# A change to a kernel

A Trainium2 kernel in raw Bass. Each change is traced through the code before it is run; then its result is given, and at the end why.

## The inputs

From the reference program:

~~~python
kernel_name = 'mk_dlrm_tower_d1_rec_r8_758a94'
~~~

The reference program's inputs, by name, type and shape:

~~~text
dense_ctx: float32 [2048, 16]
ids: int32 [2048, 40]
tbl_0: float32 [1000, 64]
tbl_1: float32 [1250, 64]
tbl_2: float32 [1000, 64]
tbl_3: float32 [12500, 64]
tbl_4: float32 [12500, 64]
tbl_5: float32 [1000, 64]
tbl_6: float32 [1000, 64]
tbl_7: float32 [1000, 64]
tbl_8: float32 [12500, 64]
tbl_9: float32 [12500, 64]
tbl_10: float32 [1000, 64]
tbl_11: float32 [125000, 64]
tbl_12: float32 [1250, 64]
tbl_13: float32 [125000, 64]
tbl_14: float32 [1000, 64]
tbl_15: float32 [1250, 64]
tbl_16: float32 [1250, 64]
tbl_17: float32 [1250, 64]
tbl_18: float32 [125000, 64]
tbl_19: float32 [12500, 64]
tbl_20: float32 [1000, 64]
tbl_21: float32 [12500, 64]
tbl_22: float32 [1250, 64]
tbl_23: float32 [1000, 64]
tbl_24: float32 [1000, 64]
tbl_25: float32 [12500, 64]
tbl_26: float32 [1000, 64]
tbl_27: float32 [1000, 64]
tbl_28: float32 [1000, 64]
tbl_29: float32 [12500, 64]
tbl_30: float32 [1000, 64]
tbl_31: float32 [1000, 64]
tbl_32: float32 [1000, 64]
tbl_33: float32 [1000, 64]
tbl_34: float32 [1000, 64]
tbl_35: float32 [1000, 64]
tbl_36: float32 [1000, 64]
tbl_37: float32 [1250, 64]
tbl_38: float32 [1250, 64]
tbl_39: float32 [1000, 64]
W_top1: float32 [796, 512]
b_top1: float32 [512]
W_top2: float32 [512, 256]
b_top2: float32 [256]
W_top3: float32 [256, 1]
L0_rec_W: float32 [780, 64, 64]
~~~

## The kernel

This version passes the check below. Parts that the changes do not touch are left out, as marked.

~~~python
from contextlib import ExitStack
import concourse.bass as bass
import numpy as np
from concourse import mybir
ALU = mybir.AluOpType
ACT = mybir.ActivationFunctionType
AX = mybir.AxisListType
F32 = mybir.dt.float32
I32 = mybir.dt.int32
P = 128
FIELDS, DIM = 40, 64
DUOS = FIELDS // 2
QUADS = DUOS // 4
BLOCK = 512
SUBS = BLOCK // P
NB = 4
H1, H2 = 512, 256
M1, M2 = H1 // P, H2 // P
MOVED = [0, 3, 4, 6, 7]
FOLD = 2 * 8
GROUP = 4
HALF = GROUP // 2
X_SLOTS = 24
ROW_SLOTS = 12
WF_SLOTS, WR_SLOTS = 4, 2
U_SLOTS = 3
FPROD_SLOTS = 10
Z_SPARE = 2
RPROD_SLOTS = {"V": 2, "A": 2, "P": 2}
SUM_LAG = 3
HOT = 4
HOT_PARTS = 125
HOT_FIELDS = [2 * (DUOS - 1 - n) + par for n in range(HOT) for par in range(2)]
TABLE_ROWS = {32: 1000, 33: 1000, 34: 1000, 35: 1000, 36: 1000, 37: 1250, 38: 1250, 39: 1000}
HOT_SPLIT = [TABLE_ROWS[f] // HOT_PARTS for f in HOT_FIELDS]
HOT_AT = [DIM * sum(HOT_SPLIT[:i]) for i in range(len(HOT_SPLIT) + 1)]
HOT_STEPS = [(2 * n + par, c) for n in range(HOT) for c in range(max(HOT_SPLIT[2 * n:2 * n + 2]))
             for par in range(2) if c < HOT_SPLIT[2 * n + par]]
HOT_END = [max(i for i, (h, _) in enumerate(HOT_STEPS) if h // 2 == n) + 1 for n in range(HOT)]
HOT_SLOTS = 14
# ... lines 41 to 47 left out
STANDING = standing_units()
CHUNKS_R = [(q, k) for q in range(QUADS) for k in range(MOVED[q])]
MOVING = [("R", c, s) for c in range(len(CHUNKS_R)) for s in range(SUBS)]
NF, NR = len(STANDING), len(MOVING)
NC = len(CHUNKS_R)
GROUPS = NF // GROUP
NT = 2 * NF
Z_TILES = 64
K_GROUPS = Z_TILES // (2 * GROUP)
ZF = -(-NT // Z_TILES)
Z_LAST = NT - Z_TILES * (ZF - 1)
R_PAIRS = NC * FOLD
ZR = -(-R_PAIRS // P)
ZK = ZF + ZR
DENSE = 16
DENSE_CHUNK, DENSE_ROW = (ZF - 1, 96) if Z_LAST <= 48 else (ZK - 1, R_PAIRS % P)
# ... lines 64 to 68 left out
def z_strips(k):
    return 3 if k == ZF - 1 == DENSE_CHUNK else 4
# ... lines 71 to 79 left out
    kind, n, k = STANDING[f]
# ... lines 81 to 91 left out
    for f, (kind, _, _) in enumerate(STANDING):
# ... lines 93 to 122 left out
UNIT_COST, SUMS_COST, TURN_COST, LAYER_COST = 9, 38, 8, 33
GATHER_COST, GATHER_DELAY, FOLD_COST = 50, 30, 32
FIRST_GATHER = 45
HOT_READY, HOT_COST = 80, 75
LEAD = 5
V_EACH = [1, 0, 0, 0]
A_MOST = 2
MLP_GAP = 8
BREAK = 3
P_SHARE = [0.0, 0.2, 0.2, 0.3]
def tail_of(b):
    return ([("zr", b, c) for c in range(ZR)] + [("l1", b, m) for m in range(M1)] +
            [("l2", b, m) for m in range(M2)] + [("l3", b, 0)])
def plan():
    order, pool, owner, units = [], [], {}, []
    t, pool_t = 0, FIRST_GATHER
    arrived, free_row = {}, {}
    turned, gathered, handed = 0, 2 * HOT, 0
    arrived.update({v: HOT_READY for v in range(HOT)})
    left_in_quad = {}
    mlp = []
    unit_at = {}
    last_use = {}
    for b in range(NB):
        for n in range(DUOS):
            uses = [("F", f) for f, (_, m, k) in enumerate(STANDING) if n in (m, k)]
            uses += [("R", r) for r, (_, c, _) in enumerate(MOVING) if CHUNKS_R[c][1] == n]
            last_use[b, n] = uses
    done = {(b, kind): 0 for b in range(NB) for kind in "FR"}
    def x_free(v):
        if v < X_SLOTS:
            return True
        b, n = divmod(v - X_SLOTS, DUOS)
        return all(i < done[b, kind] for kind, i in last_use[b, n])
    def rows_free(v):
        if v < ROW_SLOTS:
            return True
        b, n = divmod(v - ROW_SLOTS, DUOS)
        if v - ROW_SLOTS >= turned:
            return False
        last = max([r for r, (_, c, _) in enumerate(MOVING) if CHUNKS_R[c][0] == n // 4], default=-1)
        return done[b, "R"] > last
    def advance():
        nonlocal pool_t, gathered, handed
        while True:
            if handed < len(units) - 3 and units[handed][1] != "R":
                handed += 1
            elif handed < len(units) - 3 and owner.get(handed) != "P" and handed in owner:
                handed += 1
            elif handed < len(units) - 3 and owner.get(handed) == "P":
                pool.append(("sum", handed, 0))
                pool_t = max(pool_t, t) + FOLD_COST
                handed += 1
            elif gathered < 2 * DUOS * NB and rows_free(gathered // 2) and pool_t <= t + GATHER_COST:
                if gathered // 2 >= ROW_SLOTS:
                    pool_t = max(pool_t, t - UNIT_COST)
                pool.append(("gather", gathered // 2, gathered % 2))
                pool_t += GATHER_COST
                arrived[gathered // 2] = pool_t + GATHER_DELAY
                gathered += 1
            else:
                return
    def turn():
        nonlocal t, turned
        order.append(("duo", *divmod(turned, DUOS)))
        t += HOT_COST if turned < HOT else TURN_COST
        turned += 1
    def deal(rest, b):
        to_a = 0
        for i, w in enumerate(rest):
            dealt[b] += P_SHARE[b]
            if dealt[b] >= 1:
                owner[w] = "P"
                dealt[b] -= 1
            elif to_a < A_MOST and (i + 1) * A_MOST >= (to_a + 1) * len(rest) or len(rest) <= A_MOST:
                owner[w] = "A"
                to_a += 1
            else:
                owner[w] = "V"
    dealt = [0.0] * NB
    def may_turn(by):
        advance()
        return turned < DUOS * NB and turned in arrived and gathered >= 2 * turned + 2 and (
            arrived[turned] <= by) and x_free(turned)
    sums = []
    window, next_step, since = [], 0, 0
    for b in range(NB):
        f = r = 0
        while f < NF or r < NR:
            base = DUOS * b
            advance()
            ready_f = f < NF and base + STANDING[f][1] < turned
            ready_r = r < NR and base + CHUNKS_R[MOVING[r][1]][1] < turned and (
                arrived.get(base + 4 * CHUNKS_R[MOVING[r][1]][0] + 3, t + 1) <= t)
            ahead = min(f + 3, NF - 1)
            if f < NF and base + STANDING[ahead][1] >= turned and may_turn(t):
                turn()
                continue
            want_r = r < NR and r * (NF - 8) <= (f - 4) * NR
            if want_r and ready_r:
                kind = "R"
            elif ready_f:
                kind = "F"
            elif ready_r:
                kind = "R"
            else:
                while not may_turn(t):
                    t += 5
                turn()
                continue
            u = len(units)
            while sums and sums[0][0] <= u:
                _, sb, sg = sums.pop(0)
                for i, w in enumerate(reversed(window)):
                    if i < V_EACH[b]:
                        owner[w] = "V"
                deal([w for w in window if w not in owner], b)
                window = []
                advance()
                order.append(("sum", sb, sg))
                t += SUMS_COST
                if sb == b - 1 and sg == GROUPS - 1:
                    mlp = tail_of(b - 1)
                since = 0
            if since == BREAK:
                if mlp and len(units) >= next_step and turned > base + STANDING[min(f, NF - 1)][1] + 1:
                    what = mlp.pop(0)
                    order.append(what)
                    t += TURN_COST if what[0] == "zr" else LAYER_COST
                    next_step = len(units) + (0 if what[0] == "zr" else MLP_GAP)
                elif may_turn(t):
                    turn()
            if kind == "R":
                units.append((b, *MOVING[r]))
                r += 1
                window.append(u)
            else:
                units.append((b, *STANDING[f]))
                if f % GROUP == GROUP - 1:
                    sums.append((u + 1 + SUM_LAG, b, f // GROUP))
                f += 1
            done[b, "F"], done[b, "R"] = f, r
            order.append(("unit", b, u))
            t += UNIT_COST
            since += 1
    b = NB - 1
    deal(window, b)
    order += [("sum", *s[1:]) for s in sums]
    order += tail_of(b)
    units += [(NB, "", 0, 0)] * 3
    advance()
    del units[-3:]
    return order, pool, owner, units
ORDER, POOL, OWNER, ALL = plan()
F_UNITS = [u for u, (_, kind, _, _) in enumerate(ALL) if kind != "R"]
R_UNITS = [u for u, (_, kind, _, _) in enumerate(ALL) if kind == "R"]
F_AT = {u: f for f, u in enumerate(F_UNITS)}
R_AT = {u: r for r, u in enumerate(R_UNITS)}
SUMMED = {e: [u for u in R_UNITS if OWNER[u] == e] for e in "VAP"}
SUM_AT = {u: i for e in "VAP" for i, u in enumerate(SUMMED[e])}
TURN_AT = {ev: i for i, ev in enumerate(ev for ev in ORDER if ev[0] in ("duo", "zr", "l1", "l2", "l3"))}
def last_use(b, n):
    return max(u for u, (c, kind, m, k) in enumerate(ALL)
               if c == b and (n == CHUNKS_R[m][1] if kind == "R" else n in (m, k)))
LAST_USE = {(b, n): last_use(b, n) for b in range(NB) for n in range(DUOS)}
def last_rows_use(b, q):
    return max([u for u in R_UNITS if ALL[u][0] == b and CHUNKS_R[ALL[u][2]][0] == q], default=None)
ROWS_USE = {(b, q): last_rows_use(b, q) for b in range(NB) for q in range(QUADS)}
def act_pieces():
    out, due = {}, []
    for u in range(len(ALL)):
        if u and OWNER.get(u - 1) == "A":
            due += [(u - 1, j) for j in range(0, FOLD, 2)]
        now = 3
        if OWNER.get(u) == "A":
            now = max(now, sum(SUM_AT[w] <= SUM_AT[u] - RPROD_SLOTS["A"] for w, _ in due))
        out[u] = due[:now]
        del due[:now]
    out[len(ALL) - 1] += due
    return out
ACT_PIECES = act_pieces()
def dlrm_tower(nc, dense_t, ids, first_ids, tables, mlp_w, w_standing, w_moving, out):
    first_tail = TURN_AT["l1", NB - 1, 0]
    with ExitStack() as ctx:
        def sb(name, shape, dt=F32):
            return ctx.enter_context(nc.sbuf_tensor(name, shape, dt))
        def psum(name, shape):
            return ctx.enter_context(nc.psum_tensor(name, shape, F32))
        def sem(name):
            return ctx.enter_context(nc.semaphore(name))
# ... lines 313 to 320 left out
        rprod = {e: sb(f"rprod_{e}", [P, RPROD_SLOTS[e], 2, 8 * DIM]) for e in "VAP"}
        zb = sb("zb", [P, SUBS, R_PAIRS])
        acts = sb("acts", [P, ZK + Z_SPARE + M1 + M2, BLOCK])
        mlp_sb = sb("mlp_sb", [P, W1_COLS + W2_COLS + M1 + M2 + M2])
        ident = sb("ident", [P, P])
# ... lines 326 to 331 left out
        hot = acts
# ... lines 333 to 352 left out
        rows_free = sem("rows_free")
# ... lines 354 to 357 left out
        turned = sem("turned")
# ... lines 359 to 361 left out
        r_sums = {e: sem(f"r_sums_{e}") for e in "VAP"}
# ... lines 363 to 370 left out
        def z_slot(b, k):
            return (ZF * b + k) % (ZF + Z_SPARE) if k < ZF else k + Z_SPARE
        def zb_free(engine, u):
            b, _, c, _ = ALL[u]
            if b:
                engine.wait_ge(turned, TURN_AT["zr", b - 1, FOLD * c // P] + 1)
        def products_of(u):
            e = OWNER[u]
            return rprod[e][:, SUM_AT[u] % RPROD_SLOTS[e]]
# ... lines 380 to 407 left out
        def _(pool):
# ... lines 409 to 432 left out
            def sum_over_d(u):
                _, _, c, s = ALL[u]
                i = SUM_AT[u]
                of = products_of(u).rearrange("p h (e d) -> p (h e) d", d=DIM)
                pool.wait_ge(prods_done, u + 1)
                width, step = DIM // 2, 0
                while width > 1:
                    if step:
                        pool.wait_ge(fold_step, 5 * i + step)
                    nc.gpsimd.tensor_tensor(of[:, :, 0:width], of[:, :, 0:width], of[:, :, width:2 * width],
                                            ALU.add).then_inc(fold_step, 1)
                    width, step = width // 2, step + 1
                pool.wait_ge(fold_step, 5 * i + step)
                zb_free(pool, u)
                nc.gpsimd.tensor_tensor(zb[:, s, FOLD * c:FOLD * (c + 1)].rearrange("p (a o) -> p a o", o=1),
                                        of[:, :, 0:1], of[:, :, 1:2], ALU.add).then_inc(r_sums["P"], 1)
# ... lines 449 to 455 left out
        def _(pe):
# ... lines 457 to 462 left out
            def duo(b, n):
                ev = ("duo", b, n)
                bank = bank_for(ev, TURN_AT[ev])
                v = DUOS * b + n
                if v < HOT:
                    for i in range(HOT_END[v - 1] if v else 0, HOT_END[v]):
                        h, c = HOT_STEPS[i]
                        if c == 0:
                            pe.wait_ge(hot_in[h], 2 * 16)
                        pe.wait_ge(hot_built, i + 1)
                        at = HOT_AT[h] + DIM * c
                        op = pe.matmul(bank[h % 2 * DIM:(h % 2 + 1) * DIM, :], tables_sb[:, at:at + DIM],
                                       hot[0:HOT_PARTS, i % HOT_SLOTS, :], start=(c == 0),
                                       stop=(c == HOT_SPLIT[h] - 1))
                        op.then_inc(turned if i + 1 == HOT_END[v] else hot_used, 1)
                    return
                pe.wait_ge(rows_in[v % ROW_SLOTS], 2 * 16 * SUBS * rows_turn(v))
                for s in range(SUBS):
                    op = pe.transpose(bank[:, s * P:(s + 1) * P], rows[:, v % ROW_SLOTS, s, :], ident[:])
                op.then_inc(turned, 1)
# ... lines 483 to 528 left out
            def turn_z(b, c):
# ... lines 530 to 536 left out
                for s in range(SUBS):
                    op = pe.transpose(bank[0:columns, s * P:(s + 1) * P], zb[:, s, c * P:c * P + columns], ident[:])
# ... lines 539 to 588 left out
        def _(dve):
# ... lines 590 to 594 left out
            def build(i):
                h, c = HOT_STEPS[i]
                if c == 0:
                    dve.wait_ge(hot_in[h], 2 * 16)
                if i >= HOT_SLOTS:
                    old = i - HOT_SLOTS
                    if old + 1 in HOT_END:
                        dve.wait_ge(turned, TURN_AT["duo", 0, HOT_END.index(old + 1)] + 1)
                    else:
                        dve.wait_ge(hot_used, old + 1 - sum(end <= old for end in HOT_END))
                split = sorted(set(HOT_SPLIT)).index(HOT_SPLIT[h])
                nc.vector.tensor_scalar(hot[0:HOT_PARTS, i % HOT_SLOTS, :], hot_ids[h][0:HOT_PARTS, :],
                                        row_of[0:HOT_PARTS, split, c:c + 1], None,
                                        ALU.is_equal).then_inc(hot_built, 1)
# ... lines 609 to 640 left out
            def sum_over_d(u):
                _, _, c, s = ALL[u]
                zb_free(dve, u)
                dve.wait_ge(prods_done, u + 1)
                nc.vector.tensor_reduce(zb[:, s, FOLD * c:FOLD * (c + 1)],
                                        products_of(u).rearrange("p h (e d) -> p (h e) d", d=DIM),
                                        AX.X, ALU.add).then_inc(r_sums["V"], 1)
            summed = 0
            for what, b, u in ORDER:
                if what == "unit":
                    if OWNER.get(u) == "V" and SUM_AT[u] - summed >= RPROD_SLOTS["V"]:
                        sum_over_d(SUMMED["V"][summed])
                        summed += 1
                    products(u)
                    done = u
                elif what == "duo" and b == 0 and u < HOT:
# ... lines 657 to 659 left out
                elif what in ("sum", "l1", "l2"):
                    while summed < len(SUMMED["V"]) and SUMMED["V"][summed] <= done:
                        sum_over_d(SUMMED["V"][summed])
                        summed += 1
            while summed < len(SUMMED["V"]):
                sum_over_d(SUMMED["V"][summed])
                summed += 1
        @block.scalar
        def _(act):
            def bank_of(ev):
                use = TURN_AT[ev]
                act.wait_ge(turned, use + 1)
                return turn_ps if use <= first_tail else u_ps[:, use - first_tail - 1, :]
# ... lines 673 to 675 left out
            def duo(b, n):
                bank = bank_of(("duo", b, n))
                v = DUOS * b + n
                if v >= X_SLOTS:
                    act.wait_ge(prods_done, LAST_USE[divmod(v - X_SLOTS, DUOS)] + 1)
                nc.scalar.copy(x[:, v % X_SLOTS, :], bank[:, :]).then_inc(turn_read, 1)
                if v == HOT - 1:
                    load_dense(0)
            def sum_over_d(u, first):
                _, _, c, s = ALL[u]
                if first == 0:
                    zb_free(act, u)
                    act.wait_ge(prods_done, u + 1)
                of = products_of(u).rearrange("p h (e d) -> p (h e) d", d=DIM)
                for j in range(first, first + 2):
                    op = nc.scalar.activation(of[:, j, :], of[:, j, :], ACT.Copy,
                                              accum_out=zb[:, s, FOLD * c + j:FOLD * c + j + 1])
                if first + 2 == FOLD:
                    op.then_inc(r_sums["A"], 1)
            def move_z(b, k):
                act.wait_ge(sums_done, 2 * (GROUPS * b + min(K_GROUPS * (k + 1), GROUPS)))
                n_rows = DENSE_ROW if k == DENSE_CHUNK else P
                if b and k == Z_SPARE:
                    act.wait_ge(turned, TURN_AT["l1", b - 1, M1 - 1] + 1)
                nc.scalar.copy(z_sb[0:n_rows, z_slot(b, k), :], z_ps[0:n_rows, :]).then_inc(z_read, 1)
            def move_zr(b, c):
                bank = bank_of(("zr", b, c))
                columns = min(P, R_PAIRS - P * c)
                nc.scalar.copy(z_sb[0:columns, z_slot(b, ZF + c), :], bank[0:columns, :]).then_inc(turn_read, 1)
            def layer(ev):
                what, b, m = ev
                bank = bank_of(ev)
                if what == "l1":
                    if m == 0 and b == 0:
                        act.wait_ge(mlp_in, 16)
                    if m == 0 and b:
                        act.wait_ge(y_out, 16 * b)
                    nc.scalar.activation(h1_sb[:, m, :], bank[:, :], ACT.Relu,
                                         bias=b1_sb[:, m:m + 1]).then_inc(turn_read, 1)
                    if m == M1 - 1 and b + 1 < NB:
                        load_dense(b + 1)
                elif what == "l2":
                    nc.scalar.activation(h2_sb[:, m, :], bank[:, :], ACT.Relu,
                                         bias=b2_sb[:, m:m + 1]).then_inc(turn_read, 1)
                else:
                    nc.scalar.copy(y_row, bank[0:1, :]).then_inc(turn_read, 1)
                    act.wait_ge(turn_read, TURN_AT[ev] + 1)
                    act.dma_start(out.rearrange("n o -> o n")[:, BLOCK * b:BLOCK * (b + 1)],
                                  y_row).then_inc(y_out, 16)
# ... lines 725 to 730 left out
            for ev in ORDER:
                what, b, n = ev
                if what == "duo":
                    duo(b, n)
                elif what == "unit":
                    for u, first in ACT_PIECES[n]:
                        sum_over_d(u, first)
                elif what == "zr":
                    move_zr(b, n)
                elif what == "sum":
                    if n % K_GROUPS == K_GROUPS - 1 or n == GROUPS - 1:
                        move_z(b, n // K_GROUPS)
                elif what in ("l1", "l2", "l3"):
                    layer(ev)
            act.wait_ge(y_out, 16 * NB)
def kernel(**inputs):
# ... lines 747 to 750 left out
    def dram(name, a):
        arrays[name] = np.ascontiguousarray(a)
        return nc.dram_tensor(name, a.shape, mybir.dt.from_np(arrays[name].dtype), kind="ExternalInput").ap()
# ... lines 754 to 764 left out
    out = nc.dram_tensor("out_y", (batch, 1), F32, kind="ExternalOutput").ap()
# ... lines 766 to 769 left out
~~~

## The check

Each version is built for the chip and then run in the instruction-level simulator with its race detector on. The run must end, and the outputs must be finite and agree with the reference within bounds. A version can fail by a data race, a semaphore race, a deadlock, NaN or inf, wrong values, a read of memory that it has not written, or a refusal by the build. The simulator fills memory that was never written with NaN and refuses most reads of bytes that still belong to an earlier tile. The race detector takes semaphore waits and drains, with what follows from them, as order. Queue order serves between TensorE's matmuls and transposes, except in the row-tile case below; on another engine it does not order a compute instruction's write after an earlier compute instruction's read, whatever the distance. It also counts as data races, when nothing orders them, two engines on one PSUM bank and 32-partition quadrant, reads included; two matmuls from different row tiles of one tiling mode into one bank and quadrant; and two Pool instructions in which different Q7 cores both read or both write the same 16 partitions, the cores being counted from each operand's start partition. A wait on an engine's compute instruction covers its earlier compute instructions. Most reads of SBUF or PSUM bytes last written under another tensor's name are refused, padding included.

## Change 1, to the kernel above

~~~diff
--- before.py
+++ after.py
@@ -16,7 +16,7 @@
 NB = 4
 H1, H2 = 512, 256
 M1, M2 = H1 // P, H2 // P
-MOVED = [0, 3, 4, 6, 7]
+MOVED = [0, 4, 5, 7, 8]
 FOLD = 2 * 8
 GROUP = 4
 HALF = GROUP // 2
@@ -24,10 +24,9 @@
 ROW_SLOTS = 12
 WF_SLOTS, WR_SLOTS = 4, 2
 U_SLOTS = 3
-FPROD_SLOTS = 10
+FPROD_SLOTS = 9
 Z_SPARE = 2
-RPROD_SLOTS = {"V": 2, "A": 2, "P": 2}
-SUM_LAG = 3
+RPROD_SLOTS = {'V': 2, 'A': 3, 'P': 2}
 HOT = 4
 HOT_PARTS = 125
 HOT_FIELDS = [2 * (DUOS - 1 - n) + par for n in range(HOT) for par in range(2)]
@@ -120,160 +119,372 @@
     lay2 = w2.reshape(M1, P, H2).transpose(1, 0, 2)
     return np.concatenate([lay1.reshape(P, -1), lay2.reshape(P, -1), b1.reshape(M1, P).T, b2.reshape(M2, P).T,
                            w3.reshape(M2, P).T], axis=1)
-UNIT_COST, SUMS_COST, TURN_COST, LAYER_COST = 9, 38, 8, 33
-GATHER_COST, GATHER_DELAY, FOLD_COST = 50, 30, 32
-FIRST_GATHER = 45
-HOT_READY, HOT_COST = 80, 75
-LEAD = 5
-V_EACH = [1, 0, 0, 0]
-A_MOST = 2
-MLP_GAP = 8
-BREAK = 3
-P_SHARE = [0.0, 0.2, 0.2, 0.3]
+T_UNIT, T_SUMS, T_DUO, T_PASS, T_TURN = 0.846, 0.41 * GROUP, 0.44, 0.858, 0.17
+T_PROD, T_VSUM, T_PART, T_COPY, T_RELU = 1.131, 1.127, 0.48, 0.58, 0.69
+T_GATHER, T_ROWS, T_FOLD = 5.0, 2.5, 3.3
+LAG_PE, LAG_DVE, LAG_ACT, LAG_POOL = 0.225, 0.15, 0.09, 0.08
+T_FIRST = 4.3
+T_HOT, T_BUILD, T_TABLE, T_TABLES = 0.423, 0.35, 5.5, 2.8
+LEAD, LEAST, ROWS_LEAD = 4, 2, 3
+STALL, GAP = 0.05, 0.2
+MLP_GAP, MLP_PACE = 4, 14
+AHEAD, BEHIND = 0, 6
+A_MOST, P_MOST = 1.5, 2
 def tail_of(b):
     return ([("zr", b, c) for c in range(ZR)] + [("l1", b, m) for m in range(M1)] +
             [("l2", b, m) for m in range(M2)] + [("l3", b, 0)])
-def plan():
-    order, pool, owner, units = [], [], {}, []
-    t, pool_t = 0, FIRST_GATHER
-    arrived, free_row = {}, {}
-    turned, gathered, handed = 0, 2 * HOT, 0
-    arrived.update({v: HOT_READY for v in range(HOT)})
-    left_in_quad = {}
-    mlp = []
-    unit_at = {}
-    last_use = {}
-    for b in range(NB):
-        for n in range(DUOS):
-            uses = [("F", f) for f, (_, m, k) in enumerate(STANDING) if n in (m, k)]
-            uses += [("R", r) for r, (_, c, _) in enumerate(MOVING) if CHUNKS_R[c][1] == n]
-            last_use[b, n] = uses
-    done = {(b, kind): 0 for b in range(NB) for kind in "FR"}
-    def x_free(v):
-        if v < X_SLOTS:
-            return True
-        b, n = divmod(v - X_SLOTS, DUOS)
-        return all(i < done[b, kind] for kind, i in last_use[b, n])
-    def rows_free(v):
-        if v < ROW_SLOTS:
-            return True
-        b, n = divmod(v - ROW_SLOTS, DUOS)
-        if v - ROW_SLOTS >= turned:
-            return False
-        last = max([r for r, (_, c, _) in enumerate(MOVING) if CHUNKS_R[c][0] == n // 4], default=-1)
-        return done[b, "R"] > last
-    def advance():
-        nonlocal pool_t, gathered, handed
-        while True:
-            if handed < len(units) - 3 and units[handed][1] != "R":
-                handed += 1
-            elif handed < len(units) - 3 and owner.get(handed) != "P" and handed in owner:
-                handed += 1
-            elif handed < len(units) - 3 and owner.get(handed) == "P":
-                pool.append(("sum", handed, 0))
-                pool_t = max(pool_t, t) + FOLD_COST
-                handed += 1
-            elif gathered < 2 * DUOS * NB and rows_free(gathered // 2) and pool_t <= t + GATHER_COST:
-                if gathered // 2 >= ROW_SLOTS:
-                    pool_t = max(pool_t, t - UNIT_COST)
-                pool.append(("gather", gathered // 2, gathered % 2))
-                pool_t += GATHER_COST
-                arrived[gathered // 2] = pool_t + GATHER_DELAY
-                gathered += 1
+class Plan:
+    def __init__(self):
+        self.order, self.pool, self.dve, self.act = [], [], [], []
+        self.units, self.owner = [], {}
+        self.pe_t, self.dve_t, self.act_t, self.pool_t = 0.0, 0.0, 0.0, T_FIRST
+        self.prod_at, self.half_at, self.z_at = [], [], []
+        self.rsum_at, self.copied, self.arrived, self.turned_at = {}, {}, {}, []
+        self.bank_at = 0.0
+        self.outstanding = {"A": [], "V": [], "P": []}
+        self.queue = {e: [] for e in "VAP"}
+        self.parts = []
+        self.gathered, self.built = 2 * HOT, 0
+        self.f_units, self.r_units = [], []
+        self.rows_of = {}
+        self.mode = "main"
+        self.steps_at, self.builds_at = [], []
+        self.uses_f = {n: max(f for f, (_, m, k) in enumerate(STANDING) if n in (m, k)) for n in range(DUOS)}
+        self.uses_r = {n: max([r for r, (_, c, _) in enumerate(MOVING) if CHUNKS_R[c][1] == n], default=-1)
+                       for n in range(DUOS)}
+        self.quad_r = {q: max([r for r, (_, c, _) in enumerate(MOVING) if CHUNKS_R[c][0] == q], default=-1)
+                       for q in range(QUADS)}
+    def rows_free(self, v):
+        old = v - ROW_SLOTS
+        if old < 0:
+            return 0.0
+        if old < HOT:
+            return self.builds_at[-1] if len(self.builds_at) == len(HOT_STEPS) else None
+        if old >= len(self.turned_at):
+            return None
+        b, n = divmod(old, DUOS)
+        at = self.turned_at[old]
+        r = self.quad_r[n // 4]
+        if r >= 0:
+            if NR * b + r >= len(self.r_units):
+                return None
+            at = max(at, self.prod_at[self.r_units[NR * b + r]])
+        return at
+    def run_pool(self, until):
+        while self.pool_t < until:
+            v = self.gathered // 2
+            free = self.rows_free(v) if v < DUOS * NB else None
+            fold = self.queue["P"][0] if self.queue["P"] else None
+            fold_at = max(self.pool_t, self.prod_at[fold]) if fold is not None else None
+            gather_at = max(self.pool_t, free) if free is not None else None
+            hurry = v - len(self.turned_at) < ROWS_LEAD
+            if gather_at is not None and (fold is None or gather_at <= fold_at and hurry or gather_at + T_GATHER < fold_at):
+                if gather_at >= until:
+                    return
+                self.pool.append(("gather", v, self.gathered % 2))
+                self.pool_t = gather_at + T_GATHER
+                self.gathered += 1
+                if self.gathered % 2 == 0:
+                    self.arrived[v] = self.pool_t + T_ROWS
+            elif fold is not None:
+                if fold_at >= until:
+                    return
+                self.fold()
             else:
                 return
-    def turn():
-        nonlocal t, turned
-        order.append(("duo", *divmod(turned, DUOS)))
-        t += HOT_COST if turned < HOT else TURN_COST
-        turned += 1
-    def deal(rest, b):
-        to_a = 0
-        for i, w in enumerate(rest):
-            dealt[b] += P_SHARE[b]
-            if dealt[b] >= 1:
-                owner[w] = "P"
-                dealt[b] -= 1
-            elif to_a < A_MOST and (i + 1) * A_MOST >= (to_a + 1) * len(rest) or len(rest) <= A_MOST:
-                owner[w] = "A"
-                to_a += 1
-            else:
-                owner[w] = "V"
-    dealt = [0.0] * NB
-    def may_turn(by):
-        advance()
-        return turned < DUOS * NB and turned in arrived and gathered >= 2 * turned + 2 and (
-            arrived[turned] <= by) and x_free(turned)
-    sums = []
-    window, next_step, since = [], 0, 0
-    for b in range(NB):
-        f = r = 0
-        while f < NF or r < NR:
-            base = DUOS * b
-            advance()
-            ready_f = f < NF and base + STANDING[f][1] < turned
-            ready_r = r < NR and base + CHUNKS_R[MOVING[r][1]][1] < turned and (
-                arrived.get(base + 4 * CHUNKS_R[MOVING[r][1]][0] + 3, t + 1) <= t)
-            ahead = min(f + 3, NF - 1)
-            if f < NF and base + STANDING[ahead][1] >= turned and may_turn(t):
-                turn()
-                continue
-            want_r = r < NR and r * (NF - 8) <= (f - 4) * NR
-            if want_r and ready_r:
-                kind = "R"
-            elif ready_f:
-                kind = "F"
-            elif ready_r:
-                kind = "R"
-            else:
-                while not may_turn(t):
-                    t += 5
-                turn()
-                continue
-            u = len(units)
-            while sums and sums[0][0] <= u:
-                _, sb, sg = sums.pop(0)
-                for i, w in enumerate(reversed(window)):
-                    if i < V_EACH[b]:
-                        owner[w] = "V"
-                deal([w for w in window if w not in owner], b)
-                window = []
-                advance()
-                order.append(("sum", sb, sg))
-                t += SUMS_COST
-                if sb == b - 1 and sg == GROUPS - 1:
-                    mlp = tail_of(b - 1)
-                since = 0
-            if since == BREAK:
-                if mlp and len(units) >= next_step and turned > base + STANDING[min(f, NF - 1)][1] + 1:
-                    what = mlp.pop(0)
-                    order.append(what)
-                    t += TURN_COST if what[0] == "zr" else LAYER_COST
-                    next_step = len(units) + (0 if what[0] == "zr" else MLP_GAP)
-                elif may_turn(t):
-                    turn()
-            if kind == "R":
-                units.append((b, *MOVING[r]))
-                r += 1
-                window.append(u)
-            else:
-                units.append((b, *STANDING[f]))
-                if f % GROUP == GROUP - 1:
-                    sums.append((u + 1 + SUM_LAG, b, f // GROUP))
-                f += 1
-            done[b, "F"], done[b, "R"] = f, r
-            order.append(("unit", b, u))
-            t += UNIT_COST
-            since += 1
-    b = NB - 1
-    deal(window, b)
-    order += [("sum", *s[1:]) for s in sums]
-    order += tail_of(b)
-    units += [(NB, "", 0, 0)] * 3
-    advance()
-    del units[-3:]
-    return order, pool, owner, units
-ORDER, POOL, OWNER, ALL = plan()
+    def fold(self):
+        u = self.queue["P"].pop(0)
+        self.pool.append(("sum", u, 0))
+        self.pool_t = max(self.pool_t, self.prod_at[u]) + T_FOLD
+        self.rsum_at[u] = self.pool_t + LAG_POOL
+    def part(self):
+        u, j = self.parts.pop(0)
+        self.act.append(("part", u, j))
+        self.act_t = max(self.act_t, self.prod_at[u]) + T_PART
+        if j + 2 == FOLD:
+            self.rsum_at[u] = self.act_t + LAG_ACT
+    def run_act(self, until):
+        while self.parts and max(self.act_t, self.prod_at[self.parts[0][0]]) < until:
+            self.part()
+    def do_act(self, what, ready, time):
+        self.run_act(ready)
+        self.act.append(what)
+        self.act_t = max(self.act_t, ready) + time
+        return self.act_t + LAG_ACT
+    def vsum(self):
+        u = self.queue["V"].pop(0)
+        self.dve.append(("sum", u))
+        self.dve_t = max(self.dve_t, self.prod_at[u] - LAG_DVE) + T_VSUM
+        self.rsum_at[u] = self.dve_t + LAG_DVE
+    def slot_free(self, e):
+        mine = [u for u in self.r_units if self.owner[u] == e]
+        if len(mine) < RPROD_SLOTS[e]:
+            return 0.0
+        u = mine[-RPROD_SLOTS[e]]
+        if u in self.rsum_at:
+            return self.rsum_at[u]
+        if e == "A":
+            n = sum(w <= u for w, _ in self.parts)
+            return max(self.act_t, self.prod_at[u]) + n * T_PART
+        if e == "P":
+            return max(self.pool_t, self.prod_at[u]) + T_FOLD * (1 + self.queue["P"].index(u))
+        return self.dve_t + T_VSUM
+    def take(self, u, ready):
+        _, kind, n, _ = self.units[u]
+        if kind == "R":
+            b = self.units[u][0]
+            ready = max(ready, *(self.arrived[v] for v in range(DUOS * b + 4 * CHUNKS_R[n][0], DUOS * b + 4 * CHUNKS_R[n][0] + 4)))
+            self.owner_of(u, ready)
+            e = self.owner[u]
+        while self.queue["V"] and max(self.dve_t, self.prod_at[self.queue["V"][0]] - LAG_DVE) + GAP <= ready:
+            self.vsum()
+        if kind == "R":
+            mine = [w for w in self.r_units if self.owner[w] == e]
+            if len(mine) >= RPROD_SLOTS[e]:
+                old = mine[-RPROD_SLOTS[e]]
+                while old not in self.rsum_at:
+                    if e == "A":
+                        self.part()
+                    elif e == "P":
+                        self.run_pool(self.pool_t + 0.01) if self.queue["P"][0] != old else self.fold()
+                    else:
+                        self.vsum()
+                ready = max(ready, self.rsum_at[old])
+            self.r_units.append(u)
+            self.queue[e].append(u)
+            if e == "A":
+                self.parts += [(u, j) for j in range(0, FOLD, 2)]
+        else:
+            f = len(self.f_units)
+            if f >= FPROD_SLOTS:
+                ready = max(ready, self.half_at[(f - FPROD_SLOTS) // HALF])
+            self.f_units.append(u)
+        self.dve.append(("prod", u))
+        self.dve_t = max(self.dve_t, ready) + T_PROD
+        self.prod_at.append(self.dve_t + LAG_DVE)
+    def owner_of(self, u, ready):
+        at = max(ready, self.dve_t)
+        lead = self.gathered // 2 - len(self.turned_at)
+        idle = self.rows_free(self.gathered // 2) is None if self.gathered // 2 < DUOS * NB else True
+        backlog = len(self.parts) * T_PART + max(0.0, self.act_t - at)
+        if self.slot_free("A") <= at and backlog <= A_MOST * T_PART * FOLD / 2:
+            self.owner[u] = "A"
+        elif self.slot_free("P") <= at and len(self.queue["P"]) < P_MOST and (lead >= ROWS_LEAD or idle):
+            self.owner[u] = "P"
+        else:
+            self.owner[u] = "V"
+        return self.owner[u]
+    def turn_to(self, mode):
+        if mode == "main":
+            return 0.0
+        if self.mode == mode == "sum":
+            return 0.0
+        return 2 * T_TURN if self.mode == "main" else T_TURN
+    def duo_ready(self):
+        v = len(self.turned_at)
+        if v >= DUOS * NB:
+            return None
+        if v < HOT:
+            return T_TABLE + T_TABLES * 2 * v
+        if v not in self.arrived:
+            return None
+        if v >= X_SLOTS:
+            b, n = divmod(v - X_SLOTS, DUOS)
+            if NF * b + self.uses_f[n] >= len(self.f_units) or NR * b + self.uses_r[n] >= len(self.r_units):
+                return None
+        return max(self.arrived[v] + 0.06, self.bank_at)
+    def do_duo(self):
+        v = len(self.turned_at)
+        b, n = divmod(v, DUOS)
+        self.order.append(("duo", b, n))
+        if v < HOT:
+            self.dve.append(("hot", v))
+            t = max(self.pe_t, self.bank_at)
+            for i in range(HOT_END[v - 1] if v else 0, HOT_END[v]):
+                while self.built < min(HOT_END[v] + HOT_SLOTS, len(HOT_STEPS)) and self.built <= i:
+                    self.build()
+                t = max(t, self.builds_at[i]) + T_HOT
+                self.steps_at.append(t + LAG_PE)
+            while self.built < min(HOT_END[v] + HOT_SLOTS, len(HOT_STEPS)):
+                self.build()
+            self.pe_t = t
+        else:
+            self.pe_t = max(self.pe_t + self.turn_to("turn"), self.duo_ready()) + T_DUO
+        self.mode = "main" if v < HOT else "turn"
+        self.turned_at.append(self.pe_t + LAG_PE)
+        ready = self.turned_at[-1]
+        if v >= X_SLOTS:
+            old_b, old_n = divmod(v - X_SLOTS, DUOS)
+            ready = max(ready, self.prod_at[self.f_units[NF * old_b + self.uses_f[old_n]]])
+            if self.uses_r[old_n] >= 0:
+                ready = max(ready, self.prod_at[self.r_units[NR * old_b + self.uses_r[old_n]]])
+        self.copied[v] = self.bank_at = self.do_act(("copy", ("duo", b, n)), ready, T_COPY)
+    def build(self):
+        i = self.built
+        ready = T_TABLE + T_TABLES * HOT_STEPS[i][0]
+        if i >= HOT_SLOTS:
+            ready = max(ready, self.steps_at[i - HOT_SLOTS])
+        self.dve_t = max(self.dve_t, ready) + T_BUILD
+        self.builds_at.append(self.dve_t + LAG_DVE)
+        self.built += 1
+    def do_sums(self, b, g):
+        self.order.append(("sum", b, g))
+        first = NF * b + GROUP * g
+        t = self.pe_t + self.turn_to("sum")
+        if g % K_GROUPS == 0 and self.z_at:
+            t = max(t, self.z_at[-1])
+        for h in range(2):
+            t = max(t, self.prod_at[self.f_units[first + HALF * (h + 1) - 1]]) + T_SUMS / 2
+            self.half_at.append(t + LAG_PE)
+        self.pe_t, self.mode = t, "sum"
+        if g % K_GROUPS == K_GROUPS - 1 or g == GROUPS - 1:
+            k = g // K_GROUPS
+            ready = self.half_at[-1]
+            if b and k == Z_SPARE:
+                ready = max(ready, self.done["l1", b - 1, M1 - 1])
+            self.z_at.append(self.do_act(("z", b, k), ready, T_COPY))
+    def step_ready(self, ev):
+        what, b, n = ev
+        at = self.bank_at
+        if what == "zr":
+            for u in self.r_units:
+                if self.units[u][0] == b and FOLD * self.units[u][2] < P * (n + 1):
+                    if u not in self.rsum_at:
+                        return None
+                    at = max(at, self.rsum_at[u])
+        elif what == "l1":
+            at = max(at, self.z_at[ZF * (b + 1) - 1]) if len(self.z_at) >= ZF * (b + 1) else None
+        return at
+    def do_step(self, ev):
+        what, b, n = ev
+        self.order.append(ev)
+        if what == "zr":
+            while self.step_ready(ev) is None:
+                late = [u for u in self.r_units if u not in self.rsum_at and self.units[u][0] == b]
+                e = self.owner[late[0]]
+                if e == "A":
+                    self.part()
+                elif e == "V":
+                    self.vsum()
+                elif self.queue["P"]:
+                    self.fold()
+        passes = {"zr": T_DUO / T_PASS, "l1": ZK, "l2": M1, "l3": M2}[what]
+        ready = self.step_ready(ev)
+        self.pe_t = max(self.pe_t + self.turn_to("turn"), ready) + T_PASS * passes
+        self.mode = "turn"
+        self.done[ev] = self.pe_t + LAG_PE
+        self.bank_at = self.do_act(("copy", ev), self.done[ev], T_COPY if what in ("zr", "l3") else T_RELU)
+    def do_unit(self, unit):
+        u = len(self.units)
+        v = DUOS * unit[0] + (CHUNKS_R[unit[2]][1] if unit[1] == "R" else unit[2])
+        t = max(self.pe_t, self.copied[v])
+        if u >= U_SLOTS:
+            at = self.prod_at[u - U_SLOTS]
+            if at > t:
+                t = at + 0.1
+        self.units.append(unit)
+        self.order.append(("unit", unit[0], u))
+        self.pe_t, self.mode = t + T_UNIT, "main"
+        self.take(u, self.pe_t + LAG_PE)
+    def run(self):
+        self.done = {}
+        sums, mlp, last_step = [], [], -MLP_PACE
+        for b in range(NB):
+            base, f, r = DUOS * b, 0, 0
+            while f < NF or r < NR:
+                self.run_pool(self.pe_t)
+                self.run_act(self.pe_t)
+                u = len(self.units)
+                turned = len(self.turned_at)
+                need = base + STANDING[min(f, NF - 1)][1]
+                ready_f = f < NF and need < turned
+                ready_r = r < NR and base + CHUNKS_R[MOVING[r][1]][1] < turned and (
+                    self.arrived.get(base + 4 * CHUNKS_R[MOVING[r][1]][0] + 3, 9e9) <= self.pe_t + 1)
+                due = (f - 4) * NR / (NF - 8) - r
+                relaxed = (self.slot_free("A") <= self.pe_t + T_UNIT and len(self.parts) <= 6) if ready_r else False
+                if ready_r and (not ready_f or due >= BEHIND or due > 0 or due > -AHEAD and relaxed):
+                    unit = (b, *MOVING[r])
+                    if ready_f and 0 < due < BEHIND and not relaxed and len(self.queue["V"]) > 1:
+                        unit = (b, *STANDING[f])
+                elif ready_f:
+                    unit = (b, *STANDING[f])
+                else:
+                    unit = None
+                main_at = max(self.pe_t, self.prod_at[u - U_SLOTS] if u >= U_SLOTS else 0.0)
+                stall = main_at - self.pe_t
+                if unit:
+                    v = base + (CHUNKS_R[unit[2]][1] if unit[1] == "R" else unit[2])
+                    stall = max(stall, self.copied[v] - self.pe_t)
+                sum_ready = None
+                if sums:
+                    last = NF * sums[0][0] + GROUP * sums[0][1] + GROUP - 1
+                    sum_ready = self.prod_at[self.f_units[last]]
+                duo_at = self.duo_ready()
+                step_at = None
+                if mlp and turned > need + LEAST:
+                    step_at = self.step_ready(mlp[0])
+                soon = self.pe_t + max(stall, 0.3)
+                must_sum = sums and unit and unit[1] != "R" and (
+                    len(self.f_units) + 1 - FPROD_SLOTS >= NF * sums[0][0] + GROUP * sums[0][1])
+                must_step = mlp and any(ev[0] in ("zr", "l1") for ev in mlp) and sums and (
+                    sums[0][1] >= K_GROUPS * (Z_SPARE + 1) - 1)
+                if must_step:
+                    what = "step"
+                elif must_sum:
+                    what = "sum"
+                elif unit is None:
+                    what = "duo" if duo_at is not None else "sum"
+                    if duo_at is not None and sums and sum_ready < duo_at - 1:
+                        what = "sum"
+                elif turned < base + DUOS + LEAD and duo_at is not None and duo_at <= soon and turned <= need + LEAST and (
+                        stall > STALL or turned <= need + 1 and f < NF and base + STANDING[min(f + 3, NF - 1)][1] >= turned):
+                    what = "duo"
+                elif step_at is not None and u - last_step >= MLP_PACE and step_at <= soon and (stall > 0 or self.mode != "main"):
+                    what = "step"
+                elif stall > STALL and sums and sum_ready <= soon:
+                    what = "sum"
+                elif stall > STALL and duo_at is not None and duo_at <= soon and turned <= need + LEAD:
+                    what = "duo"
+                elif stall > STALL and step_at is not None and step_at <= soon and u - last_step >= MLP_GAP:
+                    what = "step"
+                else:
+                    what = "unit"
+                if what == "sum":
+                    sb, sg = sums.pop(0)
+                    self.do_sums(sb, sg)
+                    if sb == b - 1 and sg == GROUPS - 1:
+                        mlp = tail_of(sb)
+                elif what == "duo":
+                    if duo_at is None:
+                        raise ValueError("nothing can be done")
+                    self.do_duo()
+                elif what == "step":
+                    ev = mlp.pop(0)
+                    self.do_step(ev)
+                    last_step = u if ev[0] != "zr" else last_step
+                elif what == "unit":
+                    if unit is None:
+                        raise ValueError("nothing can be done")
+                    self.do_unit(unit)
+                    if unit[1] == "R":
+                        r += 1
+                    else:
+                        f += 1
+                        if f % GROUP == 0:
+                            sums.append((b, f // GROUP - 1))
+        for s in sums:
+            self.do_sums(*s)
+        for ev in tail_of(NB - 1):
+            self.do_step(ev)
+        while self.parts:
+            self.part()
+        while self.queue["V"]:
+            self.vsum()
+        while self.queue["P"]:
+            self.fold()
+        return self
+PLAN = Plan().run()
+ORDER, POOL, OWNER, ALL = PLAN.order, PLAN.pool, PLAN.owner, PLAN.units
 F_UNITS = [u for u, (_, kind, _, _) in enumerate(ALL) if kind != "R"]
 R_UNITS = [u for u, (_, kind, _, _) in enumerate(ALL) if kind == "R"]
 F_AT = {u: f for f, u in enumerate(F_UNITS)}
@@ -288,19 +499,6 @@
 def last_rows_use(b, q):
     return max([u for u in R_UNITS if ALL[u][0] == b and CHUNKS_R[ALL[u][2]][0] == q], default=None)
 ROWS_USE = {(b, q): last_rows_use(b, q) for b in range(NB) for q in range(QUADS)}
-def act_pieces():
-    out, due = {}, []
-    for u in range(len(ALL)):
-        if u and OWNER.get(u - 1) == "A":
-            due += [(u - 1, j) for j in range(0, FOLD, 2)]
-        now = 3
-        if OWNER.get(u) == "A":
-            now = max(now, sum(SUM_AT[w] <= SUM_AT[u] - RPROD_SLOTS["A"] for w, _ in due))
-        out[u] = due[:now]
-        del due[:now]
-    out[len(ALL) - 1] += due
-    return out
-ACT_PIECES = act_pieces()
 def dlrm_tower(nc, dense_t, ids, first_ids, tables, mlp_w, w_standing, w_moving, out):
     first_tail = TURN_AT["l1", NB - 1, 0]
     with ExitStack() as ctx:
@@ -645,25 +843,15 @@
                 nc.vector.tensor_reduce(zb[:, s, FOLD * c:FOLD * (c + 1)],
                                         products_of(u).rearrange("p h (e d) -> p (h e) d", d=DIM),
                                         AX.X, ALU.add).then_inc(r_sums["V"], 1)
-            summed = 0
-            for what, b, u in ORDER:
-                if what == "unit":
-                    if OWNER.get(u) == "V" and SUM_AT[u] - summed >= RPROD_SLOTS["V"]:
-                        sum_over_d(SUMMED["V"][summed])
-                        summed += 1
+            for what, u in PLAN.dve:
+                if what == "prod":
                     products(u)
-                    done = u
-                elif what == "duo" and b == 0 and u < HOT:
+                elif what == "sum":
+                    sum_over_d(u)
+                else:
                     while built < min(HOT_END[u] + HOT_SLOTS, len(HOT_STEPS)):
                         build(built)
                         built += 1
-                elif what in ("sum", "l1", "l2"):
-                    while summed < len(SUMMED["V"]) and SUMMED["V"][summed] <= done:
-                        sum_over_d(SUMMED["V"][summed])
-                        summed += 1
-            while summed < len(SUMMED["V"]):
-                sum_over_d(SUMMED["V"][summed])
-                summed += 1
         @block.scalar
         def _(act):
             def bank_of(ev):
@@ -728,20 +916,19 @@
                               first_ids[h:h + 1, :].partition_broadcast(HOT_PARTS)).then_inc(hot_in[h], 16)
                 act.dma_start(tables_sb[:, at:at + DIM * HOT_SPLIT[h]],
                               tables[f].rearrange("(p r) d -> p (r d)", p=HOT_PARTS)).then_inc(hot_in[h], 16)
-            for ev in ORDER:
-                what, b, n = ev
-                if what == "duo":
-                    duo(b, n)
-                elif what == "unit":
-                    for u, first in ACT_PIECES[n]:
-                        sum_over_d(u, first)
-                elif what == "zr":
-                    move_zr(b, n)
-                elif what == "sum":
-                    if n % K_GROUPS == K_GROUPS - 1 or n == GROUPS - 1:
-                        move_z(b, n // K_GROUPS)
-                elif what in ("l1", "l2", "l3"):
-                    layer(ev)
+            for what, *which in PLAN.act:
+                if what == "part":
+                    sum_over_d(*which)
+                elif what == "z":
+                    move_z(*which)
+                else:
+                    ev, = which
+                    if ev[0] == "duo":
+                        duo(*ev[1:])
+                    elif ev[0] == "zr":
+                        move_zr(*ev[1:])
+                    else:
+                        layer(ev)
             act.wait_ge(y_out, 16 * NB)
 def kernel(**inputs):
     import concourse.bacc as bacc
~~~

### Trace

1. Hunks in order.
 - MOVED goes from [0,3,4,6,7] to [0,4,5,7,8]. This touches CHUNKS_R, MOVING, STANDING, NC, NF, GROUPS, ZF, ZR, zb and the dense row.
 - FPROD_SLOTS goes 10 to 9; RPROD_SLOTS["A"] goes 2 to 3; SUM_LAG goes.
 - `plan()` becomes class `Plan`, which yields order, pool, dve, act, units and owner.
 - `act_pieces` goes; ACT pieces now come from PLAN.act.
 - The DVE main loop walks PLAN.dve.
 - The ACT main loop walks PLAN.act.

2. Shape counts. NC was 20 and is 0+4+5+7+8 = 24. A chunk covers duo k against the four duos of quad q, and k < MOVED[q] <= 4q holds for all q (4<=4, 5<=8, 7<=12, 8<=16), so no chunk meets its own quad. R_PAIRS = 24*16 = 384, ZR = 3 as before (320 also gave 3). NR = 96. Duo pairs left standing: 190-96 = 94 against 110. `standing_units` is left out. If intra-duo pairs take 10 units, NF goes 120 to 104; either way the fall is 16, a multiple of GROUP, so divisibility by 4 is kept.

3. Does R_PAIRS % P = 0 break the dense row? `DENSE_CHUNK, DENSE_ROW = (ZF - 1, 96) if Z_LAST <= 48 else (ZK - 1, R_PAIRS % P)`. With NF = 104, NT = 208, ZF = 4, Z_LAST = 16, so the first arm holds and row 96 is kept. Only the other arm would give row 0 on top of pairs. Before, NT = 240 gave Z_LAST = 48, the same arm. ZK stays 7, so acts stays 7+2+4+2 = 15 slots, and 14 hot slots fit.

4. Chunk 3 of z now has 16 tiles in three strips, while `move_z` copies rows 0..95. Whether every strip is written by `sums` and `z_place` is left out. The bank held chunks 0 to 2 earlier in the same run, so stale values there would be finite; whether they meet zero weights is in `lay_mlp`, also left out. No printed line shows a fault.

5. GROUPS = 26. `move_z` runs at n%8 == 7 and n == 25: g = 7, 15, 23, 25, four chunks. Plan uses the same condition in do_sums, so PLAN.act holds exactly ("z", b, 0..3). The last move_zr has min(128, 384-256) = 128 columns, legal.

6. Space. One rprod slot is 2*512*4 = 4096 bytes; zb grows 4*64*4 = 1024. An fprod slot is given back (allocation left out; 4096 bytes if it is [2, 512] fp32). Net about +1 KiB. Weight slots and ids are left out, so the total cannot be formed.

7. Sequence agreement. V sums: `take` appends to queue["V"] in unit order and vsum pops the front, so SUM_AT counts match r_sums["V"]. ACT pieces: `self.parts += [(u, j) for j in range(0, FOLD, 2)]`, FIFO, eight per unit, so first == 0 comes first and the increment comes at j = 14. Copies may fall between pieces and touch other buffers. P folds: each increments fold_step by five, `5 * i + step` still in order.

8. Removed loops and their waits. The DVE loop itself had no waits; they sit in products, build and sum_over_d, still called. Is a V slot reused before its sum? `take` runs `while old not in self.rsum_at: ... self.vsum()` before the "prod" entry, so the sum precedes it in PLAN.dve. For A the part entries are in PLAN.act, and products, left out, waits on r_sums. A third slot is indexed `SUM_AT[u] % RPROD_SLOTS[e]`, general.

9. FPROD_SLOTS = 9. Unit f = 9 needs half (9-9)//2 = 0. must_sum fires when len(f_units)+1-9 >= 4g: for g = 0 at 8 units, before unit 9 is produced. A middle trip, g = 10: fires at 48 units; f = 49 needs half 20, which is group 10. half_at always exists. An odd slot count against HALF = 2 matters only if sums reads pairs as one operand, which is left out.

10. Hot steps. do_duo for v < 4 appends ("hot", v); DVE builds to HOT_END[v]+14, each wait naming a step at i-14, below HOT_END[v], that PE does in the same duo. PE waits only on builds below HOT_END[v]. No cycle. hot aliases acts: first move_z waits on sums_done of group 7. ORDER puts hot duos 0 to 3 before units using later duos, and load_dense(0) follows the copy of duo 3.

11. Deadlock in general: Plan gives each action a time after its modelled inputs (bank, x slot, rows, u slot, fprod half, rprod slot), and each queue is filled in that order. Is any wait unmodelled? Yes: `engine.wait_ge(turned, TURN_AT["zr", b - 1, FOLD * c // P] + 1)` in zb_free. Neither part, vsum nor fold looks at zr of b-1. If ACT reached a part of batch 1 before PE's zr(0,0), with a duo copy behind it that PE needs first, the engines would lock.

12. Tested against the planner. In batch 1 the first R unit needs due = (f-4)*96/96 - r > 0, so f >= 5, unless no F unit is ready. Group 25 of batch 0 is forced by must_sum once four F units of batch 1 are done; it sets mlp = [zr0, zr1, ...] before f = 5. Steps need `turned > need + LEAST`. T_PROD 1.131 exceeds T_UNIT 0.846, so stall is usually positive, and the duo branch pulls turned up to need+3 whenever rows have arrived. The first R unit needs rows of duos 4..7 arrived, which include those duos. After a sum, mode is "sum", and zr0, whose sums were done long before, is taken if the bank is free within 0.3. Its pacing test `u - last_step >= MLP_PACE` holds because l3 of the previous tail is well back.

13. zr1 guards chunks 8 to 15 and zr2 chunks 16 to 23, roughly 32 and 64 R units later, so they have much slack. must_step forces the zr and l1 steps before group 23, which also serves move_z's wait on l1 at k == 2. The planner does not prove zr0 first, but its choices put it near the fifth F unit. The cycle remains possible only if arrivals lag.

14. Could `mlp = tail_of(sb)` drop unfinished steps? Seven paced steps at 14 units take about 100 of 200 units, so the list empties. The last batch's tail is appended whole, so first_tail still leaves six later steps for u_ps.

15. PSUM and race neighbours: turn bank use still alternates through turned and turn_read in TURN_AT order; PLAN.act copies follow ORDER because both are appended in the same call. In-place pieces and zb writes are ordered by prods_done, r_sums and zb_free. Pool order changes, but its gather waits are left out.

16. Weighing: no certain fault. The riskiest access is the batch 1 write of zb by ACT, guarded by zb_free; the line that keeps it from locking is the `due > 0` test with must_sum, which brings zr0 early. Unseen space and strip handling are the other risks. Forecast: it passes.

Verdict before the run: it passes the check (chance of passing: 71 in 100).

### Result

The version deadlocked.

~~~text
DeadlockException: Deadlock detected!
simulate(): machine quiescent with 5 timeline(s) still parked — deadlock:
  Core 0: ACT waits for PE, PE waits for ACT.
  Core 0: ACT is stuck at I-12408 (EventSemaphore, just before kernel.py:879): turned (Sem137) is 26 and must be >= 33. PE I-4966 (Matmult, kernel.py:679) would add 1, but comes 4 instructions after I-4962, where PE is stuck; 93 more instructions would add to it.
  Core 0: PE is stuck at I-4962 (EventSemaphore, just before kernel.py:679): turn_read (Sem138) is 25 and must be >= 26. ACT I-12415 (TensorCopy, kernel.py:869) would add 1, but comes 6 instructions after I-12408, where ACT is stuck; 94 more instructions would add to it.
  Core 0: DVE is stuck at I-9411 (EventSemaphore, just before kernel.py:825): mains_done (Sem139) is 211 and must be >= 212. PE I-4969 (Matmult, kernel.py:703) would add 1, but comes 6 instructions after I-4962, where PE is stuck; 588 more instructions would add to it.
  Core 0: SP is stuck at I-222 (DMACopy, kernel.py:590): mains_done (Sem139) is 211 and must be >= 212. PE I-4969 (Matmult, kernel.py:703) would add 1, but comes 6 instructions after I-4962, where PE is stuck; 588 more instructions would add to it.
  Core 0: PL is stuck at I-1657 (EventSemaphore, just before kernel.py:627): prods_done (Sem140) is 211 and must be >= 236. DVE I-9412 (TensorTensor, kernel.py:825) would add 1, but comes 1 instruction after I-9411, where DVE is stuck; 588 more instructions would add to it.
~~~

## Trying a fix

Step 11 found this cycle. ACT's `zb_free` wait in `sum_over_d` needs `turned` 33 (it has 26); the copy raising `turn_read` from 25 to 26 stands behind it in `PLAN.act`, and PE needs that copy first. `run` must order the guarding zr before each R unit.

~~~diff
--- before.py
+++ after.py
@@ -429,8 +429,11 @@
                 must_step = mlp and any(ev[0] in ("zr", "l1") for ev in mlp) and sums and (
                     sums[0][1] >= K_GROUPS * (Z_SPARE + 1) - 1)
+                must_zr = b and unit and unit[1] == "R" and ("zr", b - 1, FOLD * unit[2] // P) not in self.done
                 if must_step:
                     what = "step"
                 elif must_sum:
                     what = "sum"
+                elif must_zr:
+                    what = "step" if mlp else "sum"
                 elif unit is None:
                     what = "duo" if duo_at is not None else "sum"
~~~

Every R unit of a later batch now follows its guarding zr in `ORDER`, so all three engines' sums enter their queues after that step. If `mlp` is empty, the pending sums are taken until group 25 supplies the tail. The zr needs only sums of the earlier batch, so no new cycle appears. The changed schedule could expose a left-out wait or a race beyond unit 211; that is the main doubt. No space is added. Chance of passing: 77 in 100.

The patched version passed the check.

The pass confirms that ordering zr(b-1) before the R units it guards removes the cycle; the patched version was not run on a chip. The patch cures the fault, but it holds back an R unit's matmul and product too, though only its sum writes `zb`, so that overlap is given up. Holding the entries back in `part`, `vsum` and `fold` until zr is in `self.done` would be narrower; it was not run, and the loops in `take` that force an old sum would then have to take the zr step first. The try's "The zr needs only sums of the earlier batch" leaves out the bank: the message shows PE waiting on `turn_read`, so a zr also needs the copies of the turns before it. With `must_zr`, those copies stand in `PLAN.act` ahead of every piece that waits for that zr. The waits in `bank_for` and `turn_z` themselves are in left-out lines. The branch `"step" if mlp else "sum"` was not tested alone.

## Why change 1 failed

The rule comes from the code and the message: a queue stops at an unmet wait, so nothing may stand behind `zb_free` that its zr needs. The Trainium skill's hang page names unsatisfiable semaphore waits as a cause, so a chip would hang too. Before the change, a `BREAK` took a pending tail step before `may_turn`, and zr steps set no gap, which likely kept copies from falling between; that was not run.

The trace in hindsight. Step 11 found the exact cycle; step 12 dismissed it: "zr0, whose sums were done long before, is taken if the bank is free within 0.3". With step 13 it assumed that zr(0,0) lands near the fifth F unit of batch 1. It followed the first duo branch (`turned <= need + LEAST`), but not how `need` itself rises with `f`, which lets that branch take further duos. The plan put twelve batch 1 duos before zr(0,0): the wait for 33 places that step at turn 32, after the 20 duos of batch 0 and 12 more. Step 13's "The cycle remains possible only if arrivals lag" rests on the same assumption and is unsupported.

Step 12 also says that the pacing test holds because of "l3 of the previous tail"; at zr(0,0) there is no previous tail, and the start value `-MLP_PACE` satisfies it. Step 16's "line that keeps it from locking" is no guard: `due > 0` and `must_sum` do not look at zr. The patched version adds `must_zr`, which does, and it holds whatever the estimated times are.

To carry over. When a static planner starts emitting each engine's queue, check that every semaphore wait in the emitted code is a modelled input of the action. A wait that is missing, such as `zb_free` here, must be shown safe by a hard order between the queues, not by estimated times.
